# A change to a kernel

A Trainium2 kernel in Tile for eight cores. Each change is traced through the code before it is run; then its result is given, and at the end why.

## The inputs

From the reference program:

~~~python
kernel_name = 'mk_adaln_d1_jaxref_r4_e501ff'
_drawn_inputs = setup_float32
def setup_float32(seed: int=0):
    np.random.seed(seed)
    _w = jnp.asarray
    def _L0_attn_setup():
        import jax, jax.numpy as jnp
        import numpy as np
        N_HEAD = 16
        key = jax.random.key(0)
        k1, k2, k3 = jax.random.split(key, 3)
        B, T, C = (4, 512, 512)
        x = jax.random.normal(k1, (B, T, C), dtype=jnp.float32)
        W_attn = jax.random.normal(k2, (3 * C, C), dtype=jnp.float32) * 0.02
        W_proj = jax.random.normal(k3, (C, C), dtype=jnp.float32) * 0.02
        return {'x': x, 'W_attn': W_attn, 'W_proj': W_proj}
    _L0_attn_in = _L0_attn_setup()
    def _L0_ffn_setup():
        import jax, jax.numpy as jnp
        import numpy as np
        B, P = (32, 64)
        DIMS = [512, 1024, 1024, 512]
        key = jax.random.key(0)
        ks = jax.random.split(key, 7)
        def lin(k, fan_out, fan_in):
            s = 1.0 / np.sqrt(fan_in)
            return jax.random.uniform(k, (fan_out, fan_in), jnp.float32, -s, s)
        return {'classifier_input': jax.random.normal(ks[0], (B, P, DIMS[0]), jnp.float32), 'W1': lin(ks[1], DIMS[1], DIMS[0]), 'b1': jax.random.uniform(ks[2], (DIMS[1],), jnp.float32, -0.02, 0.02), 'W2': lin(ks[3], DIMS[2], DIMS[1]), 'b2': jax.random.uniform(ks[4], (DIMS[2],), jnp.float32, -0.02, 0.02), 'W3': lin(ks[5], DIMS[3], DIMS[2]), 'b3': jax.random.uniform(ks[6], (DIMS[3],), jnp.float32, -0.02, 0.02)}
    _L0_ffn_in = _L0_ffn_setup()
    _L0_c = _w((lambda *s: np.random.randn(*s).astype(np.float32) * 0.05)(8, 512))
    _L0_wmod = _w((lambda *s: np.random.randn(*s).astype(np.float32) * 0.05)(512, 6 * 512) * 512 ** (-0.5))
    _d = {'L0_attn_x': _L0_attn_in['x'], 'L0_attn_W_attn': _L0_attn_in['W_attn'], 'L0_attn_W_proj': _L0_attn_in['W_proj'], 'L0_ffn_W1': _L0_ffn_in['W1'], 'L0_ffn_b1': _L0_ffn_in['b1'], 'L0_ffn_W2': _L0_ffn_in['W2'], 'L0_ffn_b2': _L0_ffn_in['b2'], 'L0_ffn_W3': _L0_ffn_in['W3'], 'L0_ffn_b3': _L0_ffn_in['b3'], 'L0_c': _L0_c, 'L0_wmod': _L0_wmod}
    _x0 = _d['L0_attn_x']
    _d['L0_attn_x'] = jax.random.normal(jax.random.fold_in(jax.random.key(0), 1), (8, 512, 512), dtype=_x0.dtype)
    del _x0
    return _d
def setup_float32(seed=0):
    import zlib
    import numpy as np
    out = dict(_drawn_inputs(seed))
    spreads = {}
    factors = {'L0_attn_W_attn': 8.0,
     'L0_attn_W_proj': 8.0,
     'L0_ffn_W1': 10.56,
     'L0_ffn_b1': 64.0,
     'L0_ffn_b2': 64.0,
     'L0_ffn_b3': 63.723,
     'L0_ffn_W2': 2.973}
    for name, (base, spread) in spreads.items():
        noise = np.random.default_rng([zlib.crc32(name.encode()), seed]).standard_normal(out[name].shape)
        drawn = base * np.exp(spread * noise) if base else spread * noise
        out[name] = jnp.asarray(drawn.astype(out[name].dtype))
    for name, factor in factors.items():
        out[name] = (out[name] * factor).astype(out[name].dtype)
    return out
def setup_inputs():
    return {k: jnp.asarray(v).astype(jnp.bfloat16) for k, v in setup_float32(0).items()}
~~~

## The kernel

This version passes the check below.

~~~python
import concourse.bass as bass
import concourse.tile as tile
from concourse import mybir
from concourse.libnrt import PhysicalAddress, TRN2_NUM_CORES_PER_NODE
from concourse.replica_groups import (
    get_dma_mask_from_physical,
    logical_to_physical_core_id,
)
F32 = mybir.dt.float32
BF16 = mybir.dt.bfloat16
ALU = mybir.AluOpType
ACT = mybir.ActivationFunctionType
AX = mybir.AxisListType
ENG = mybir.EngineType
P = 128
BATCH = ("core_a", "core_b", "hbm")
NG = {0: 4, 1: 2, 2: 1, 3: 1}
SCALE = float(32.0 ** -0.5)
GAP = object()
WARM = True
def input_shard_spec():
    return {
        "L0_attn_x": (BATCH, None, None),
        "L0_c": (BATCH, None),
    }
def rank0_route(arm):
    node, rank = arm.pa.node_id, arm.logical % 8
    mine = arm.logical % TRN2_NUM_CORES_PER_NODE
    phys0 = logical_to_physical_core_id(mine - rank, node)
    me = logical_to_physical_core_id(mine, node)
    target = PhysicalAddress.from_phys(phys0, node_id=node)
    mask = get_dma_mask_from_physical(me, phys0)
    return rank, target.pnc, target.rid, mask
def kernel(tc, ins, outs):
    nc = tc.nc
    x = ins["L0_attn_x"][0]
    c = ins["L0_c"]
    wat, wpr = ins["L0_attn_W_attn"], ins["L0_attn_W_proj"]
    w1, w2, w3 = ins["L0_ffn_W1"], ins["L0_ffn_W2"], ins["L0_ffn_W3"]
    b1, b2, b3 = ins["L0_ffn_b1"], ins["L0_ffn_b2"], ins["L0_ffn_b3"]
    wmod = ins["L0_wmod"]
    out = outs[0]
    V, S, G, T = nc.vector, nc.scalar, nc.gpsimd, nc.tensor
    from contextlib import ExitStack
    with ExitStack() as ctx:
        cp = ctx.enter_context(tc.sbuf_pool(name="const", bufs=1))
        wk = ctx.enter_context(tc.sbuf_pool(name="work", bufs=2))
        ps = ctx.enter_context(tc.psum_pool(name="ps", bufs=5))
        pg = ctx.enter_context(tc.psum_pool(name="pg", bufs=3))
        S.preload_act_table_set("natural_log_exp_and_others")
        x_sb = cp.tile([P, 4, 512], BF16, name="x_sb")
        c_sb = cp.tile([P, 4], BF16, name="c_sb")
        S.dma_start(out=c_sb[:], in_=c[0, :].rearrange("(k p) -> p k", p=P))
        for i in range(4):
            nc.sync.dma_start(out=x_sb[:, i, :], in_=x[i * P:(i + 1) * P, :])
        wm = cp.tile([P, 4, 3072], BF16, name="wm")
        wmr = wmod.rearrange("(k p) j -> p k j", p=P)
        for j in (0, 512):
            nc.sync.dma_start(out=wm[:, :, j:j + 512], in_=wmr[:, :, j:j + 512])
        waT = cp.tile([P, 4, 1536], BF16, name="waT")
        wpT = cp.tile([P, 4, 512], BF16, name="wpT")
        w1T = cp.tile([P, 4, 1024], BF16, name="w1T")
        w2T = cp.tile([P, 8, 1024], BF16, name="w2T")
        w3T = cp.tile([P, 8, 512], BF16, name="w3T")
        for f0, f1 in ((0, 256), (512, 768), (1024, 1536), (256, 512), (768, 1024)):
            nc.sync.dma_start_transpose(out=waT[:, :, f0:f1], in_=wat[f0:f1, :])
        b_sb = cp.tile([20, P], BF16, name="b_sb")
        nc.sync.dma_start(out=b_sb[0:8, :], in_=b1.rearrange("(k p) -> k p", p=P))
        nc.sync.dma_start(out=b_sb[8:16, :], in_=b2.rearrange("(k p) -> k p", p=P))
        nc.sync.dma_start(out=b_sb[16:20, :], in_=b3.rearrange("(k p) -> k p", p=P))
        nc.sync.dma_start(out=wm[:, :, 1024:3072], in_=wmr[:, :, 1024:3072])
        nc.sync.dma_start_transpose(out=wpT[:], in_=wpr[:, :])
        for f in range(2):
            nc.sync.dma_start_transpose(
                out=w1T[:, :, f * 512:(f + 1) * 512], in_=w1[f * 512:(f + 1) * 512, :])
        for f in range(4):
            nc.sync.dma_start_transpose(
                out=w2T[:, :, f * 256:(f + 1) * 256], in_=w2[f * 256:(f + 1) * 256, :])
        for f in range(2):
            nc.sync.dma_start_transpose(
                out=w3T[:, :, f * 256:(f + 1) * 256], in_=w3[f * 256:(f + 1) * 256, :])
        ident = cp.tile([P, P], BF16, name="ident")
        G.memset(ident[:], 0.0)
        G.affine_select(out=ident[:], in_=ident[:], compare_op=ALU.not_equal, fill=1.0,
                        base=0, pattern=[[-1, P]], channel_multiplier=1)
        zero = cp.tile([P, 512], BF16, name="zero")
        V.memset(zero[:], 0.0)
        warm = ps.tile([P, 512], F32, name="warm", tag="s")
        for k in range(20):
            T.matmul(warm[:], lhsT=zero[:, 0:P], rhs=zero[:], start=True, stop=True)
        eps = cp.tile([P, 1], F32, name="eps")
        V.memset(eps[:], 1e-5)
        one = cp.tile([P, 1], F32, name="one")
        V.memset(one[:], 1.0)
        mhalf = cp.tile([P, 4], F32, name="mhalf")
        G.memset(mhalf[:], -0.5)
        ones = cp.tile([P, P], BF16, name="ones")
        V.memset(ones[:], 1.0)
        M = []
        for i in range(4):
            m = cp.tile([P, P], BF16, name=f"M{i}")
            V.memset(m[:], 0.0)
            M.append(m)
        ca = wk.tile([P, 4], F32, name="ca")
        S.activation(ca[:], c_sb[:], ACT.Abs)
        S.activation(ca[:], ca[:], ACT.Exp, scale=-1.0)
        S.activation(ca[:], ca[:], ACT.Ln, bias=one[:])
        th = wk.tile([P, 4], F32, name="th")
        V.scalar_tensor_tensor(out=th[:], in0=c_sb[:], scalar=0.0, in1=ca[:], op0=ALU.min, op1=ALU.subtract)
        S.activation(th[:], th[:], ACT.Exp)
        V.tensor_tensor(out=th[:], in0=th[:], in1=c_sb[:], op=ALU.mult)
        sc = cp.tile([P, 3, 4], BF16, name="sc")
        for q in range(3):
            V.tensor_copy(out=sc[:, q, :], in_=th[:])
            if q < 2:
                V.tensor_tensor(out=th[:], in0=th[:], in1=sc[:, q, :], op=ALU.subtract)
        md = cp.tile([P, 24], F32, name="md")
        def mod_cols(j0, j1):
            mp = pg.tile([P, j1 - j0, 3], F32, name="mp", tag="g")
            for j in range(j0, j1):
                for k in range(4):
                    T.matmul(mp[:, j - j0, :], lhsT=wm[:, k, j * P:(j + 1) * P],
                             rhs=sc[:, :, k], start=(k == 0), stop=(k == 3))
            V.tensor_reduce(out=md[:, j0:j1], in_=mp[:], axis=AX.X, op=ALU.add)
        def layernorm(src, dst, w):
            n = len(src)
            st = wk.tile([P, n, 6], F32, name="st" + w)
            mv = wk.tile([P, n, 2], F32, name="mv" + w)
            for k in range(n):
                V.bn_stats(out=st[:, k, :], in_=src[k])
                V.bn_aggr(out=mv[:, k, :], in_=st[:, k, :])
            rs = wk.tile([P, n], F32, name="rs" + w)
            S.activation(rs[:], mv[:, :, 1], ACT.Ln, bias=eps[:])
            S.activation(rs[:], rs[:], ACT.Exp, scale=-0.5)
            for k in range(n):
                V.tensor_scalar(out=dst[k], in0=src[k], scalar1=mv[:, k, 0:1], scalar2=rs[:, k:k + 1],
                                op0=ALU.subtract, op1=ALU.mult)
        xn = cp.tile([P, 4, 512], BF16, name="xn")
        for i in (0, 2):
            layernorm([x_sb[:, i, :], x_sb[:, i + 1, :]], [xn[:, i, :], xn[:, i + 1, :]], "1")
        mod_cols(0, 8)
        V.tensor_scalar(out=md[:, 4:8], in0=md[:, 4:8], scalar1=1.0, scalar2=None, op0=ALU.add)
        h1T = cp.tile([P, 4, 512], BF16, name="h1T")
        for ct in range(4):
            tp = ps.tile([P, 512], BF16, name="tp", tag="s")
            for i in range(4):
                T.transpose(tp[:, i * P:(i + 1) * P], xn[:, i, ct * P:(ct + 1) * P], ident[:])
            if ct % 2:
                S.activation(h1T[:, ct, :], tp[:], ACT.Identity, bias=md[:, ct:ct + 1], scale=md[:, 4 + ct:5 + ct])
            else:
                V.tensor_scalar(out=h1T[:, ct, :], in0=tp[:], scalar1=md[:, 4 + ct:5 + ct],
                                scalar2=md[:, ct:ct + 1], op0=ALU.mult, op1=ALU.add)
        maskn = cp.tile([P, P], BF16, name="maskn")
        G.memset(maskn[:], 0.0)
        G.affine_select(out=maskn[:], in_=maskn[:], compare_op=ALU.is_ge, fill=-1e30,
                        base=0, pattern=[[-1, P]], channel_multiplier=1)
        maskT = cp.tile([P, P], BF16, name="maskT")
        G.memset(maskT[:], 0.0)
        G.affine_select(out=maskT[:], in_=maskT[:], compare_op=ALU.is_ge, fill=-1e30,
                        base=0, pattern=[[1, P]], channel_multiplier=-1)
        sel4 = cp.tile([P, 4], BF16, name="sel4")
        G.memset(sel4[:], 0.0)
        for r in range(4):
            G.affine_select(out=sel4[:], in_=sel4[:], compare_op=ALU.not_equal, fill=-1.0,
                            base=-32 * r, pattern=[[-1, 4]], channel_multiplier=1)
        sel = cp.tile([P, 4, P], BF16, name="sel")
        G.tensor_copy(out=sel[:], in_=sel4[:, :, None].to_broadcast([P, 4, P]))
        QT = cp.tile([P, 4, 512], BF16, name="QT")
        KT = cp.tile([P, 4, 512], BF16, name="KT")
        vsb = cp.tile([P, 4, 512], BF16, name="vsb")
        def qk(g):
            for ft, dst in ((g, QT), (4 + g, KT)):
                qp = pg.tile([P, 512], F32, name="qp", tag="g")
                for ct in range(4):
                    T.matmul(qp[:], lhsT=waT[:, ct, ft * P:(ft + 1) * P], rhs=h1T[:, ct, :],
                             start=(ct == 0), stop=(ct == 3))
                    if ct < 3:
                        yield 0.27
                evac(dst[:, g, :], qp[:])
                yield 0.27
        def vproj(i):
            vp = pg.tile([P, 512], F32, name="vp", tag="g")
            for ct in range(4):
                T.matmul(vp[:], lhsT=h1T[:, ct, i * P:(i + 1) * P], rhs=waT[:, ct, 1024:1536],
                         start=(ct == 0), stop=(ct == 3))
                if ct < 3:
                    yield 0.27
            evac(vsb[:, i, :], vp[:])
            yield 0.27
        flip = [0]
        traced = set()
        def evac(dst, src):
            flip[0] ^= 1
            if flip[0]:
                S.activation(dst, src, ACT.Copy)
            else:
                V.tensor_copy(out=dst, in_=src)
        gb_sb = cp.tile([P, 3, 512], BF16, name="gb_sb")
        bT = cp.tile([P, 20], F32, name="bT")
        b1T = cp.tile([P, 8], F32, name="b1T")
        def fold_gates():
            bp = pg.tile([P, 20], BF16, name="bp", tag="g")
            T.transpose(bp[:], b_sb[:], ident[0:20, 0:20])
            V.tensor_copy(out=bT[:], in_=bp[:])
            yield 0.1
            for half in (0, 1):
                mp = pg.tile([P, 8, 3], F32, name="mp", tag="g")
                j0 = 8 + 8 * half
                for j in range(j0, j0 + 8):
                    for k in range(4):
                        T.matmul(mp[:, j - j0, :], lhsT=wm[:, k, j * P:(j + 1) * P],
                                 rhs=sc[:, :, k], start=(k == 0), stop=(k == 3))
                    if j % 4 == 3:
                        yield 0.5
                V.tensor_reduce(out=md[:, j0:j0 + 8], in_=mp[:], axis=AX.X, op=ALU.add)
            yield GAP
            V.tensor_scalar(out=md[:, 16:20], in0=md[:, 16:20], scalar1=1.0, scalar2=None, op0=ALU.add)
            gate = cp.tile([P, 12], F32, name="gate")
            md2 = md[:, 8:24].rearrange("p (a b) -> p a b", b=4)[:, 0:4:3, :]
            ab = wk.tile([P, 2, 4], F32, name="ab")
            sg = wk.tile([P, 2, 4], F32, name="sg")
            V.tensor_scalar(out=ab[:], in0=md2, scalar1=-1.0, scalar2=0.25, op0=ALU.mult, op1=ALU.max)
            V.tensor_scalar(out=sg[:], in0=md2, scalar1=0.0, scalar2=2.0, op0=ALU.is_ge, op1=ALU.mult)
            V.tensor_tensor(out=ab[:], in0=ab[:], in1=md2, op=ALU.max)
            V.scalar_tensor_tensor(out=gate[:, 0:8].rearrange("p (a b) -> p a b", b=4), in0=sg[:], scalar=-1.0,
                                   in1=ab[:], op0=ALU.add, op1=ALU.mult)
            V.tensor_tensor(out=gate[:, 8:12], in0=gate[:, 4:8], in1=bT[:, 16:20], op=ALU.mult)
            yield GAP
            dgs = []
            for q in range(3):
                for ct in range(4):
                    dg = wk.tile([P, P], BF16, name="dg", bufs=12)
                    V.tensor_scalar(out=dg[:], in0=ident[:], scalar1=gate[:, q * 4 + ct:q * 4 + ct + 1], scalar2=None, op0=ALU.mult)
                    dgs.append(dg)
                yield GAP
            for q in range(3):
                gp = pg.tile([P, 512], F32, name="gp", tag="g")
                for ct in range(4):
                    T.matmul(gp[:, ct * P:(ct + 1) * P], lhsT=ones[:], rhs=dgs[q * 4 + ct][:], start=True, stop=True)
                S.activation(gb_sb[:, q, :], gp[:], ACT.Copy)
                yield 0.27
                yield GAP
            for ct in range(4):
                V.tensor_tensor(out=wpT[:, ct, :], in0=wpT[:, ct, :], in1=gb_sb[:, 0, :], op=ALU.mult)
            traced.add("gates")
        def fold_w1():
            while "gates" not in traced:
                yield GAP
            sbr = wk.tile([P, 4], BF16, name="sbr")
            V.tensor_copy(out=sbr[:], in_=md[:, 12:16])
            for k in range(2):
                yield GAP
            b1p = pg.tile([P, 8], F32, name="b1p", tag="g")
            for ft in range(8):
                for ct in range(4):
                    T.matmul(b1p[:, ft:ft + 1], lhsT=w1T[:, ct, ft * P:(ft + 1) * P], rhs=sbr[:, ct:ct + 1],
                             start=(ct == 0), stop=(ct == 3))
                if ft % 4 == 3:
                    yield 0.5
            V.tensor_tensor(out=b1T[:], in0=b1p[:], in1=bT[:, 0:8], op=ALU.add)
            for ct in range(4):
                yield GAP
                V.tensor_scalar(out=w1T[:, ct, :], in0=w1T[:, ct, :], scalar1=md[:, 16 + ct:17 + ct], scalar2=None, op0=ALU.mult)
            for hh in range(2):
                G.tensor_tensor(out=w3T[:, hh * 4:hh * 4 + 4, :], in0=w3T[:, hh * 4:hh * 4 + 4, :],
                                in1=gb_sb[:, 1:2, :].to_broadcast([P, 4, 512]), op=ALU.mult)
            traced.add("w1")
        aT = [cp.tile([P, 4, P], BF16, name=f"aT{i}") for i in range(4)]
        def att_scores(i, g0, rs):
            ng = NG[i]
            tiles = {r: ps.tile([P, ng, (i + 1) * P], F32, name="sq", tag="s") for r in rs}
            for r in rs:
                T.matmul(tiles[r][:, :, i * P:(i + 1) * P], lhsT=ident[:], rhs=maskn[:, None, :].to_broadcast([P, ng, P]),
                         start=True, stop=False, skip_group_check=True)
            def products():
                for gi in range(ng):
                    for r in rs:
                        pr = slice(32 * r, 32 * r + 32)
                        T.matmul(tiles[r][:, gi, :], lhsT=QT[pr, g0 + gi, i * P:(i + 1) * P],
                                 rhs=KT[pr, g0 + gi, 0:(i + 1) * P], start=False, stop=(gi == ng - 1), skip_group_check=True)
            def maxima():
                for r in rs:
                    V.tensor_reduce(out=M[i][:, 32 * r + g0:32 * r + g0 + ng], in_=tiles[r][:], axis=AX.X, op=ALU.max)
            return products, maxima
        def scores_now(i, g0, rs):
            for stage in att_scores(i, g0, rs):
                stage()
        def att_max(i):
            mp = pg.tile([P, P], BF16, name="mtp", tag="g")
            T.transpose(mp[:], M[i][:], ident[:])
            mT = wk.tile([P, P], BF16, name="mT", bufs=3)
            V.tensor_copy(out=mT[:], in_=mp[:])
            return mT
        def att_probs(i, g0, mT, ahead=None):
            ng, n = NG[i], i + 1
            tiles = [ps.tile([P, ng, n, P], F32, name="sk", tag="s") for r in range(4)]
            for r in range(4):
                T.matmul(tiles[r][:, :, i, :], lhsT=ident[:], rhs=maskT[:, None, :].to_broadcast([P, ng, P]),
                         start=True, stop=False, skip_group_check=True)
            early = att_scores(*ahead) if ahead else ()
            if early:
                early[0]()
            for gi in range(ng):
                for j in range(n):
                    for r in range(4):
                        pr = slice(32 * r, 32 * r + 32)
                        T.matmul(tiles[r][:, gi, j, :], lhsT=KT[pr, g0 + gi, j * P:(j + 1) * P],
                                 rhs=QT[pr, g0 + gi, i * P:(i + 1) * P],
                                 start=False, stop=False, skip_group_check=True)
            for gi in range(ng):
                for r in range(4):
                    pr = slice(32 * r, 32 * r + 32)
                    T.matmul(tiles[r][:, gi, :, :], lhsT=sel[pr, g0 + gi, :],
                             rhs=mT[pr, None, :].to_broadcast([32, n, P]),
                             start=False, stop=(gi == ng - 1), skip_group_check=True)
            PT = wk.tile([P, 4, ng, n, P], BF16, name="PT")
            for r in range(4):
                S.activation(PT[:, r], tiles[r][:], ACT.Exp, scale=SCALE)
            if early:
                early[1]()
            return PT
        def att_out(i, g0, PT):
            ng, n = NG[i], i + 1
            nsub = min(ng, 2)
            last = []
            for s0 in range(0, ng, nsub):
                av = pg.tile([P, 2, nsub, P], F32, name="av", tag="g")
                for kind in (1, 0):
                    for gi in range(nsub):
                        for j in range(n):
                            for r in range(4):
                                h = (g0 + s0 + gi) * 4 + r
                                lhsT = ones[:, 0:32] if kind else vsb[:, j, h * 32:(h + 1) * 32]
                                T.matmul(av[32 * r:32 * r + 32, kind, gi, :], lhsT=lhsT,
                                         rhs=PT[:, r, s0 + gi, j, :], start=(j == 0), stop=(j == n - 1))
                rec = wk.tile([P, nsub, P], F32, name="rec")
                S.activation(rec[:], av[:, 1], ACT.Ln)
                S.activation(rec[:], rec[:], ACT.Exp, scale=-1.0)
                def mult(dst=aT[i][:, g0 + s0:g0 + s0 + nsub, :], av=av, rec=rec):
                    V.tensor_tensor(out=dst, in0=av[:, 0], in1=rec[:], op=ALU.mult)
                last.append(mult)
                if len(last) > 1:
                    last.pop(0)()
            return last
        res = cp.tile([P, 4, 512], BF16, name="res")
        land = cp.tile([P, 7, 4, 512], BF16, name="land")
        def tail(i):
            while "gates" not in traced:
                yield GAP
            yp = pg.tile([P, 512], F32, name="yp", tag="g")
            for ct in range(4):
                T.matmul(yp[:], lhsT=aT[i][:, ct, :], rhs=wpT[:, ct, :], start=(ct == 0), stop=(ct == 3))
            x1 = wk.tile([P, 512], BF16, name="x1", bufs=3)
            V.tensor_tensor(out=x1[:], in0=yp[:], in1=x_sb[:, i, :], op=ALU.add)
            st = wk.tile([P, 6], F32, name="st2", bufs=4)
            V.bn_stats(out=st[:], in_=x1[:])
            mv = wk.tile([P, 2], F32, name="mv2", bufs=4)
            V.bn_aggr(out=mv[:], in_=st[:])
            ve = wk.tile([P, 1], F32, name="ve2", bufs=4)
            V.tensor_scalar(out=ve[:], in0=mv[:, 1:2], scalar1=1e-5, scalar2=None, op0=ALU.add)
            rs = wk.tile([P, 1], F32, name="rs2", bufs=4)
            G.tensor_tensor(out=rs[:], in0=ve[:], in1=mhalf[:, 0:1], op=ALU.pow)
            xb = cp.tile([P, 512], F32, name=f"x1b{i}")
            G.tensor_tensor(out=xb[:], in0=x1[:], in1=gb_sb[:, 2, :], op=ALU.add)
            yield 1.05
            yield GAP
            yield GAP
            xn2 = wk.tile([P, 512], BF16, name="xn2", bufs=3)
            V.tensor_scalar(out=xn2[:], in0=x1[:], scalar1=mv[:, 0:1], scalar2=rs[:], op0=ALU.subtract, op1=ALU.mult)
            tp2 = pg.tile([P, 4, P], BF16, name="tp2", tag="g")
            for ct in range(4):
                T.transpose(tp2[:, ct, :], xn2[:, ct * P:(ct + 1) * P], ident[:])
            h2 = wk.tile([P, 4, P], BF16, name="h2", bufs=3)
            S.activation(h2[:], tp2[:], ACT.Copy)
            yield 0.27
            yield GAP
            while "w1" not in traced:
                yield GAP
            g1 = wk.tile([P, 8, P], BF16, name="g1", bufs=3)
            g2 = wk.tile([P, 8, P], BF16, name="g2", bufs=3)
            for w, nk, src, dst, bt, b0 in ((w1T, 4, h2, g1, b1T, 0), (w2T, 8, g1, g2, bT, 8)):
                for f0 in (0, 4):
                    fp = pg.tile([P, 4, P], F32, name="fp", tag="g")
                    for f in range(4):
                        for ct in range(nk):
                            T.matmul(fp[:, f, :], lhsT=w[:, ct, (f0 + f) * P:(f0 + f + 1) * P], rhs=src[:, ct, :],
                                     start=(ct == 0), stop=(ct == nk - 1))
                        if f < 3:
                            yield 0.07 * nk
                    for f in range(4):
                        d, sr = dst[:, f0 + f, :], fp[:, f, :]
                        bias = bt[:, b0 + f0 + f:b0 + f0 + f + 1]
                        if f0:
                            V.tensor_scalar(out=d, in0=sr, scalar1=bias, scalar2=0.0, op0=ALU.add, op1=ALU.max)
                        else:
                            S.activation(d, sr, ACT.Relu, bias=bias)
                    yield 0.07 * nk
                yield GAP
            op = pg.tile([P, 512], F32, name="op", tag="g")
            for ct in range(8):
                T.matmul(op[:], lhsT=g2[:, ct, :], rhs=w3T[:, ct, :], start=(ct == 0), stop=(ct == 7))
                if ct < 7:
                    yield 0.27
            V.tensor_tensor(out=res[:, i, :], in0=op[:], in1=xb[:], op=ALU.add)
            yield 0.27
        queue = []
        def fill(budget):
            for gen in list(queue):
                while budget > 0:
                    c = next(gen, None)
                    if c is None:
                        queue.remove(gen)
                    if c is None or c is GAP:
                        break
                    budget -= c
                if budget <= 0:
                    if gen in queue:
                        queue.remove(gen)
                        queue.insert(0, gen)
                    break
            if budget > 0.2 and WARM:
                wt = pg.tile([P, 512], F32, name="wt", tag="g")
                for k in range(int(budget / 0.2)):
                    T.matmul(wt[:], lhsT=zero[:, 0:P], rhs=zero[:], start=True, stop=True)
        def run(gen):
            for _ in gen:
                pass
        steps = [(i, g0) for i in (3, 2, 1, 0) for g0 in range(0, 4, NG[i])]
        need = {g: qk(g) for g in (2, 3)}
        vs = [vproj(i) for i in range(4)]
        queue.extend(vs + [need[2], need[3], fold_gates(), fold_w1()])
        with tc.manual_schedule(engines={ENG.PE, ENG.Activation, ENG.DVE}):
            run(qk(0))
            scores_now(*steps[0], range(4))
            run(qk(1))
            done = []
            for n, st in enumerate(steps):
                nxt = steps[n + 1] if n + 1 < len(steps) else None
                if nxt and nxt[0] == 3 and nxt[1] in need:
                    run(need[nxt[1]])
                mT = att_max(st[0])
                for f in done:
                    f()
                PT = att_probs(*st, mT, (*nxt, (0,)) if nxt else None)
                if n and st[1] == 0:
                    queue.append(tail(steps[n - 1][0]))
                fill(0.6)
                if nxt:
                    scores_now(*nxt, (1,))
                    fill(0.5)
                    scores_now(*nxt, (2, 3))
                if n == 0:
                    for gen in vs:
                        run(gen)
                done = att_out(*st, PT)
                if nxt:
                    fill(0.4)
            for f in done:
                f()
            queue.append(tail(steps[-1][0]))
            live = list(queue)
            while live:
                for gen in list(live):
                    while True:
                        c = next(gen, None)
                        if c is None:
                            live.remove(gen)
                        if c is None or c is GAP:
                            break
        with tc.collective(replica_groups=[list(range(8))], shared_outs=[land[:]], sems=4) as cc:
            for arm in tc.SwitchCoreId([ENG.Pool, ENG.SP]):
                rank, pnc, rid, mask = rank0_route(arm)
                if rank:
                    for i in range(4):
                        cc.remote_dma(land[:, rank - 1, i, :], res[:, i, :], remote_sem=cc.sems[i],
                                      pid=pnc, routing_id=rid, dma_engine_mask=mask)
                else:
                    cc.wait_entry_barrier(synchronizes=[land[:]])
                    total = 0
                    for r in range(1, 8):
                        src = logical_to_physical_core_id((arm.logical % TRN2_NUM_CORES_PER_NODE) + r, arm.pa.node_id)
                        me = logical_to_physical_core_id(arm.logical % TRN2_NUM_CORES_PER_NODE, arm.pa.node_id)
                        total += get_dma_mask_from_physical(src, me).bit_count()
                    for i in range(4):
                        nc.sync.dma_start(out=out[0, i * P:(i + 1) * P, :], in_=res[:, i, :])
                    for i in range(4):
                        cc.wait_inc(cc.sems[i], total, acquire=[land[:, :, i, :]])
                        nc.sync.dma_start(
                            out=out[1:8, i * P:(i + 1) * P, :].rearrange("b p o -> p b o"), in_=land[:, :, i, :])
~~~

## The check

Each version is built for the chip and then run in the instruction-level simulator with its race detector on. The run must end, and the outputs must be finite and agree with the reference within bounds. A version can fail by a data race, a semaphore race, a deadlock, NaN or inf, wrong values, a read of memory that it has not written, or a refusal by the build. The simulator fills memory that was never written with NaN and refuses most reads of bytes that still belong to an earlier tile. Tile gives a tile its slot at its first write; tiles of one tag take their slots in the order in which the code first writes them, while other ready work may be reordered; a deadlock over slots is found when the kernel is built. The race detector takes semaphore waits and drains, with what follows from them, as order. Queue order serves between TensorE's matmuls and transposes, except in the row-tile case below; on another engine it does not order a compute instruction's write after an earlier compute instruction's read, whatever the distance. It also counts as data races, when nothing orders them, two engines on one PSUM bank and 32-partition quadrant, reads included; two matmuls from different row tiles of one tiling mode into one bank and quadrant; and two Pool instructions in which different Q7 cores both read or both write the same 16 partitions, the cores being counted from each operand's start partition. A wait on an engine's compute instruction covers its earlier compute instructions. Most reads of SBUF or PSUM bytes last written under another tensor's name are refused, padding included.

## Change 1, to the kernel above

~~~diff
--- before.py
+++ after.py
@@ -17,7 +17,8 @@
 NG = {0: 4, 1: 2, 2: 1, 3: 1}
 SCALE = float(32.0 ** -0.5)
 GAP = object()
-WARM = True
+WARM = False
+FILL = (0.9, 0.7, 0.8)
 def input_shard_spec():
     return {
         "L0_attn_x": (BATCH, None, None),
@@ -189,9 +190,16 @@
             yield 0.27
         flip = [0]
         traced = set()
+        looping = []
+        held = [None]
+        def dve(fn):
+            if held[0] is None:
+                fn()
+            else:
+                held[0].append(fn)
         def evac(dst, src):
             flip[0] ^= 1
-            if flip[0]:
+            if flip[0] or looping:
                 S.activation(dst, src, ACT.Copy)
             else:
                 V.tensor_copy(out=dst, in_=src)
@@ -199,10 +207,6 @@
         bT = cp.tile([P, 20], F32, name="bT")
         b1T = cp.tile([P, 8], F32, name="b1T")
         def fold_gates():
-            bp = pg.tile([P, 20], BF16, name="bp", tag="g")
-            T.transpose(bp[:], b_sb[:], ident[0:20, 0:20])
-            V.tensor_copy(out=bT[:], in_=bp[:])
-            yield 0.1
             for half in (0, 1):
                 mp = pg.tile([P, 8, 3], F32, name="mp", tag="g")
                 j0 = 8 + 8 * half
@@ -210,57 +214,75 @@
                     for k in range(4):
                         T.matmul(mp[:, j - j0, :], lhsT=wm[:, k, j * P:(j + 1) * P],
                                  rhs=sc[:, :, k], start=(k == 0), stop=(k == 3))
-                    if j % 4 == 3:
+                    if j % 4 == 3 and j - j0 < 7:
                         yield 0.5
-                V.tensor_reduce(out=md[:, j0:j0 + 8], in_=mp[:], axis=AX.X, op=ALU.add)
-            yield GAP
-            V.tensor_scalar(out=md[:, 16:20], in0=md[:, 16:20], scalar1=1.0, scalar2=None, op0=ALU.add)
+                dve(lambda: V.tensor_reduce(out=md[:, j0:j0 + 8], in_=mp[:], axis=AX.X, op=ALU.add))
+                yield 0.5
+            bp = pg.tile([P, 20], BF16, name="bp", tag="g")
+            T.transpose(bp[:], b_sb[:], ident[0:20, 0:20])
             gate = cp.tile([P, 12], F32, name="gate")
             md2 = md[:, 8:24].rearrange("p (a b) -> p a b", b=4)[:, 0:4:3, :]
             ab = wk.tile([P, 2, 4], F32, name="ab")
             sg = wk.tile([P, 2, 4], F32, name="sg")
-            V.tensor_scalar(out=ab[:], in0=md2, scalar1=-1.0, scalar2=0.25, op0=ALU.mult, op1=ALU.max)
-            V.tensor_scalar(out=sg[:], in0=md2, scalar1=0.0, scalar2=2.0, op0=ALU.is_ge, op1=ALU.mult)
-            V.tensor_tensor(out=ab[:], in0=ab[:], in1=md2, op=ALU.max)
-            V.scalar_tensor_tensor(out=gate[:, 0:8].rearrange("p (a b) -> p a b", b=4), in0=sg[:], scalar=-1.0,
-                                   in1=ab[:], op0=ALU.add, op1=ALU.mult)
-            V.tensor_tensor(out=gate[:, 8:12], in0=gate[:, 4:8], in1=bT[:, 16:20], op=ALU.mult)
-            yield GAP
-            dgs = []
-            for q in range(3):
+            dgs = [wk.tile([P, P], BF16, name="dg", bufs=12) for k in range(12)]
+            def gates():
+                V.tensor_copy(out=bT[:], in_=bp[:])
+                V.tensor_scalar(out=ab[:], in0=md2, scalar1=-1.0, scalar2=0.25, op0=ALU.mult, op1=ALU.max)
+                V.tensor_scalar(out=sg[:], in0=md2, scalar1=0.0, scalar2=2.0, op0=ALU.is_ge, op1=ALU.mult)
+                V.tensor_tensor(out=ab[:], in0=ab[:], in1=md2, op=ALU.max)
+                V.tensor_scalar(out=md[:, 16:20], in0=md[:, 16:20], scalar1=1.0, scalar2=None, op0=ALU.add)
+                V.scalar_tensor_tensor(out=gate[:, 0:8].rearrange("p (a b) -> p a b", b=4), in0=sg[:], scalar=-1.0,
+                                       in1=ab[:], op0=ALU.add, op1=ALU.mult)
+                V.tensor_tensor(out=gate[:, 8:12], in0=gate[:, 4:8], in1=bT[:, 16:20], op=ALU.mult)
+            def diag(q):
                 for ct in range(4):
-                    dg = wk.tile([P, P], BF16, name="dg", bufs=12)
-                    V.tensor_scalar(out=dg[:], in0=ident[:], scalar1=gate[:, q * 4 + ct:q * 4 + ct + 1], scalar2=None, op0=ALU.mult)
-                    dgs.append(dg)
-                yield GAP
+                    V.tensor_scalar(out=dgs[q * 4 + ct][:], in0=ident[:], scalar1=gate[:, q * 4 + ct:q * 4 + ct + 1],
+                                    scalar2=None, op0=ALU.mult)
+            dve(gates)
+            yield GAP
+            traced.add("mod")
+            dve(lambda: diag(0))
+            yield GAP
+            dve(lambda: diag(1))
+            yield GAP
+            dve(lambda: diag(2))
+            yield GAP
             for q in range(3):
                 gp = pg.tile([P, 512], F32, name="gp", tag="g")
                 for ct in range(4):
                     T.matmul(gp[:, ct * P:(ct + 1) * P], lhsT=ones[:], rhs=dgs[q * 4 + ct][:], start=True, stop=True)
                 S.activation(gb_sb[:, q, :], gp[:], ACT.Copy)
                 yield 0.27
-                yield GAP
-            for ct in range(4):
-                V.tensor_tensor(out=wpT[:, ct, :], in0=wpT[:, ct, :], in1=gb_sb[:, 0, :], op=ALU.mult)
+            def fold_wp():
+                for ct in range(4):
+                    V.tensor_tensor(out=wpT[:, ct, :], in0=wpT[:, ct, :], in1=gb_sb[:, 0, :], op=ALU.mult)
+            yield GAP
+            dve(fold_wp)
+            yield GAP
             traced.add("gates")
         def fold_w1():
-            while "gates" not in traced:
+            while "mod" not in traced:
                 yield GAP
             sbr = wk.tile([P, 4], BF16, name="sbr")
-            V.tensor_copy(out=sbr[:], in_=md[:, 12:16])
-            for k in range(2):
-                yield GAP
+            dve(lambda: V.tensor_copy(out=sbr[:], in_=md[:, 12:16]))
+            yield GAP
             b1p = pg.tile([P, 8], F32, name="b1p", tag="g")
             for ft in range(8):
                 for ct in range(4):
                     T.matmul(b1p[:, ft:ft + 1], lhsT=w1T[:, ct, ft * P:(ft + 1) * P], rhs=sbr[:, ct:ct + 1],
                              start=(ct == 0), stop=(ct == 3))
-                if ft % 4 == 3:
+                if ft == 3:
                     yield 0.5
-            V.tensor_tensor(out=b1T[:], in0=b1p[:], in1=bT[:, 0:8], op=ALU.add)
-            for ct in range(4):
+            def add_b1():
+                V.tensor_tensor(out=b1T[:], in0=b1p[:], in1=bT[:, 0:8], op=ALU.add)
+            def scale_w1(ct):
+                V.tensor_scalar(out=w1T[:, ct, :], in0=w1T[:, ct, :], scalar1=md[:, 16 + ct:17 + ct], scalar2=None, op0=ALU.mult)
+            dve(add_b1)
+            yield 0.5
+            for ct in range(0, 4, 2):
                 yield GAP
-                V.tensor_scalar(out=w1T[:, ct, :], in0=w1T[:, ct, :], scalar1=md[:, 16 + ct:17 + ct], scalar2=None, op0=ALU.mult)
+                dve(lambda: [scale_w1(ct), scale_w1(ct + 1)])
+            yield GAP
             for hh in range(2):
                 G.tensor_tensor(out=w3T[:, hh * 4:hh * 4 + 4, :], in0=w3T[:, hh * 4:hh * 4 + 4, :],
                                 in1=gb_sb[:, 1:2, :].to_broadcast([P, 4, 512]), op=ALU.mult)
@@ -350,6 +372,8 @@
             yp = pg.tile([P, 512], F32, name="yp", tag="g")
             for ct in range(4):
                 T.matmul(yp[:], lhsT=aT[i][:, ct, :], rhs=wpT[:, ct, :], start=(ct == 0), stop=(ct == 3))
+                yield 0.27
+            yield GAP
             x1 = wk.tile([P, 512], BF16, name="x1", bufs=3)
             V.tensor_tensor(out=x1[:], in0=yp[:], in1=x_sb[:, i, :], op=ALU.add)
             st = wk.tile([P, 6], F32, name="st2", bufs=4)
@@ -362,7 +386,6 @@
             G.tensor_tensor(out=rs[:], in0=ve[:], in1=mhalf[:, 0:1], op=ALU.pow)
             xb = cp.tile([P, 512], F32, name=f"x1b{i}")
             G.tensor_tensor(out=xb[:], in0=x1[:], in1=gb_sb[:, 2, :], op=ALU.add)
-            yield 1.05
             yield GAP
             yield GAP
             xn2 = wk.tile([P, 512], BF16, name="xn2", bufs=3)
@@ -387,13 +410,18 @@
                                      start=(ct == 0), stop=(ct == nk - 1))
                         if f < 3:
                             yield 0.07 * nk
-                    for f in range(4):
-                        d, sr = dst[:, f0 + f, :], fp[:, f, :]
-                        bias = bt[:, b0 + f0 + f:b0 + f0 + f + 1]
-                        if f0:
-                            V.tensor_scalar(out=d, in0=sr, scalar1=bias, scalar2=0.0, op0=ALU.add, op1=ALU.max)
-                        else:
-                            S.activation(d, sr, ACT.Relu, bias=bias)
+                    def relus(f0=f0, fp=fp, dst=dst, bt=bt, b0=b0):
+                        for f in range(4):
+                            d, sr = dst[:, f0 + f, :], fp[:, f, :]
+                            bias = bt[:, b0 + f0 + f:b0 + f0 + f + 1]
+                            if f0:
+                                V.tensor_scalar(out=d, in0=sr, scalar1=bias, scalar2=0.0, op0=ALU.add, op1=ALU.max)
+                            else:
+                                S.activation(d, sr, ACT.Relu, bias=bias)
+                    if f0:
+                        dve(relus)
+                    else:
+                        relus()
                     yield 0.07 * nk
                 yield GAP
             op = pg.tile([P, 512], F32, name="op", tag="g")
@@ -401,7 +429,7 @@
                 T.matmul(op[:], lhsT=g2[:, ct, :], rhs=w3T[:, ct, :], start=(ct == 0), stop=(ct == 7))
                 if ct < 7:
                     yield 0.27
-            V.tensor_tensor(out=res[:, i, :], in0=op[:], in1=xb[:], op=ALU.add)
+            dve(lambda: V.tensor_tensor(out=res[:, i, :], in0=op[:], in1=xb[:], op=ALU.add))
             yield 0.27
         queue = []
         def fill(budget):
@@ -428,33 +456,36 @@
         steps = [(i, g0) for i in (3, 2, 1, 0) for g0 in range(0, 4, NG[i])]
         need = {g: qk(g) for g in (2, 3)}
         vs = [vproj(i) for i in range(4)]
-        queue.extend(vs + [need[2], need[3], fold_gates(), fold_w1()])
+        queue.extend(vs + [need[2], fold_gates(), need[3], fold_w1()])
         with tc.manual_schedule(engines={ENG.PE, ENG.Activation, ENG.DVE}):
             run(qk(0))
             scores_now(*steps[0], range(4))
             run(qk(1))
             done = []
+            looping.append(1)
             for n, st in enumerate(steps):
                 nxt = steps[n + 1] if n + 1 < len(steps) else None
                 if nxt and nxt[0] == 3 and nxt[1] in need:
                     run(need[nxt[1]])
                 mT = att_max(st[0])
-                for f in done:
+                put_off, held[0] = held[0] or [], None
+                for f in done + put_off:
                     f()
                 PT = att_probs(*st, mT, (*nxt, (0,)) if nxt else None)
                 if n and st[1] == 0:
                     queue.append(tail(steps[n - 1][0]))
-                fill(0.6)
+                fill(FILL[0])
                 if nxt:
                     scores_now(*nxt, (1,))
-                    fill(0.5)
+                    fill(FILL[1])
                     scores_now(*nxt, (2, 3))
                 if n == 0:
                     for gen in vs:
                         run(gen)
                 done = att_out(*st, PT)
                 if nxt:
-                    fill(0.4)
+                    held[0] = []
+                    fill(FILL[2])
             for f in done:
                 f()
             queue.append(tail(steps[-1][0]))
~~~

### Trace

1. The diff, hunk by hunk.
- `WARM = False`: no `wt` filler tiles. `FILL = (0.9, 0.7, 0.8)` replaces budgets 0.6, 0.5, 0.4.
- `looping`, `held`, `dve(fn)`: DVE work may be put in a list. `evac` uses ACT only once `looping` is filled.
- `fold_gates`: `bp` moves after the `md` reduces; the gate, diagonal and `wpT` work goes through `dve`. Touches tag "g", `md`, `bT`, `gate`, `dgs`, `gb_sb`, `wpT`.
- `fold_w1`: starts on "mod"; touches `sbr`, `b1p`, `b1T`, `w1T`, `w3T`.
- `tail`: four yields of 0.27 and a GAP between the `yp` matmuls and their reader; `yield 1.05` goes; the f0=4 relus and the `res` add go through `dve`.
- Queue order: `fold_gates()` before `need[3]`.
- Main loop: held work is traced after `att_max` and `done`; `held[0] = []` before the third fill.

2. Late binding. Could `dve(lambda: V.tensor_reduce(out=md[:, j0:j0 + 8], in_=mp[:]...` run with the second half's `mp`? Only if it is held. Budgets by hand:
- n=0: fill 0.9 takes `vs[0]` to its fourth yield. Fill 0.7 takes three yields of `vs[1]`; all of `vs` are then run. The held fill takes three yields of `need[2]`.
- n=1: `run(need[2])`. Fill 0.9: `fold_gates` half 0, 0.5 and 0.5, reduce traced at once. Fill 0.7: half 1 likewise, at once. Held fill: `bp` transpose, `gates` held, GAP; then `need[3]` takes 0.53, 0.26, -0.01.

Both reduces run unheld, so `j0` and `mp` are right.

3. Gate order. n=2 flushes `gates` after `att_max`; only then do "mod", `diag(0)` and `sbr` follow. Fill 0.7 traces `diag(1)`, the `b1p` matmuls on unscaled `w1T`, and `add_b1`, whose `bT` was written by `gates`. The held fill holds `diag(2)`, flushed in n=3 before the `gp` matmuls. The `md` add to columns 16:20 does not touch `md2`, which takes 8:12 and 20:24. In n=3 `scale_w1` runs unheld with ct=0, then ct=2; `fold_wp` is unheld; `w3T` is scaled after `gb_sb`. The queue is empty at the end of n=3. Values stand here.

4. Held relus and readers. `relus` binds its loop values by defaults. After the f0=4 call come `yield 0.07 * nk` and `yield GAP`, so the next matmuls on `g1` or `g2` are traced in a later fill, after the flush. The `res` lambda reads names that never change again in that generator. After the loop `held[0]` is None, since the last step has no `nxt`. No work is lost.

5. PSUM slots of tag "g": `bufs=3`. Which tiles have their last reader traced after the next `att_max`? The last `av` always does: `mult` sits in `done`, traced after `mT = att_max(st[0])`. At the end of n=1, `bp` does too. `need[3]`'s two `qp` tiles pass in turn through the third slot (their evacs are on ACT, traced before `att_max`), then `mtp` takes it. Three slots suffice there, as long as slots come from the free ones. Rotation would already block the passing kernel, whose `av`, `qp`, `qp`, `mtp` come in that order.

6. Now the tail of i=3, called A.
- n=4: fill 0.9 takes four `yp` yields (0.63, 0.36, 0.09, -0.18). Fill 0.7: GAP. Held fill: `x1` reads `yp`, GAP.
- n=5: fill 0.9: GAP. Fill 0.7: `tp2`, `h2`, 0.27, GAP. Held fill: first `fp`, 0.52, 0.24, -0.04. Live: `av`, `fp`; one slot left for `mtp`.
- n=6: fill 0.9 ends that `fp` and takes three yields of the next; fill 0.7 ends it, then GAP. Held fill: w2's `fp`, 0.24, -0.32. Live: `av`, `fp`.
- n=7: fill 0.9 ends it (0.34, -0.22). Fill 0.7: second `fp`, 0.14, -0.42. Held fill: 0.24, then `relus` held, -0.32. Live: `av`, `fp`; `mtp` still has the third slot.

7. n=8, step (1, 0). `att_max`, `done`, and the held relus are traced. The tail of i=2, called B, is queued: [A, B].
- Fill 0.9: A yields GAP. B writes `yp`: 0.63, 0.36, 0.09, -0.18. B goes to the front; `yp` has no reader yet.
- Fill 0.7: B resumes and yields the new GAP that stands before `x1`; `yp` still unread. A writes `op`: 0.43, 0.16, -0.11, so ct 0 to 2. A goes to the front.
- `att_out`: `ng` is 2, `nsub` is 2, one `av`; its `mult` remains in `last`. It takes the third slot.
- Held fill 0.8: A first: ct 3, 4, 5 give 0.53, 0.26, -0.01. The `if budget <= 0` branch breaks out before B is visited.

At the end of n=8, `yp` is unread, `op` has ct 6 and 7 and its reader still to come, and `av` waits for `mult`.

8. n=9: `att_max(1)` writes `mp = pg.tile([P, P], BF16, name="mtp", tag="g")` by `T.transpose`. Is any of the three slots free by then? `yp`'s reader `V.tensor_tensor(out=x1[:], ...)` comes in a fill of n=9. `op`'s remaining matmuls and its reader come in those fills too. `av`'s `mult` is traced right after `att_max`, but on DVE, behind `V.tensor_copy(out=mT[:], in_=mp[:])`, which reads the transpose. `tc.manual_schedule` names PE, Activation and DVE, so those queues keep the traced order. The transpose waits for a slot; the nearest release stands behind the transpose's own reader. The cycle is closed. Padding offers no escape: the Trainium skill's PSUM page gives 8 banks per partition, and pools of 5 and 3 use them all.

9. Other places. `dgs` has 12 tiles in 12 bufs. `ab`, `sg` and `sbr` are allocated once each. ACT and DVE operands keep legal spaces, and GpSimd gets no PSUM operand. No new semaphore is touched.

10. Forecast: the late-bound lambdas close by the budget trace, and the held relus by the GAP. The fault met first is the slot cycle at n=9: `yp`, `op` and `av` hold all three "g" slots when `mtp` needs one. It follows from fixed budgets, so every build meets it, as a deadlock before any run.

Verdict before the run: it deadlocks (chance of passing: 4 in 100).

### Result

The version deadlocked.

~~~text
concourse.bass_interp.DeadlockException: Deadlock detected!
Tile mtp_1508 (needed by I-1509, InstMatmult from kernel.py::312) is waiting for a slot of tag 'g' of pool 'pg' (bufs=3); all of that tag's slots are held by av_1469, op_1455, yp_1445.
If the tiles on a line above must be live at the same time, raise bufs= for their tag or give some of them another tag.
Core 0, ins I-1511, InstTensorCopy from kernel.py::314 deadlocked waiting for instruction I-1509, InstMatmult from kernel.py::312 to complete in instruction I-1511
Core 0, ins I-1512, InstTensorTensor from kernel.py::362 deadlocked waiting for instruction I-1511, InstTensorCopy from kernel.py::314 to start in instruction I-1512
Core 0, ins I-1517, InstMatmult from kernel.py::320 deadlocked waiting for instruction I-1509, InstMatmult from kernel.py::312 to start in instruction I-1517
Core 0, ins I-1518, InstMatmult from kernel.py::320 deadlocked waiting for instruction I-1517, InstMatmult from kernel.py::320 to start in instruction I-1518
Core 0, ins I-1519, InstMatmult from kernel.py::320 deadlocked waiting for instruction I-1518, InstMatmult from kernel.py::320 to start in instruction I-1519
Core 0, ins I-1522, InstMatmult from kernel.py::295 deadlocked waiting for instruction I-1520, InstMatmult from kernel.py::320 to start in instruction I-1522
Core 0, ins I-1523, InstMatmult from kernel.py::301 deadlocked waiting for instruction I-1520, InstMatmult from kernel.py::320 to start in instruction I-1523
Core 0, ins I-1523, InstMatmult from kernel.py::301 deadlocked waiting for instruction I-1522, InstMatmult from kernel.py::295 to start in instruction I-1523
Core 0, ins I-1524, InstMatmult from kernel.py::301 deadlocked waiting for instruction I-1520, InstMatmult from /o
~~~

## Trying a fix

Steps 7 and 8 found it: mtp_1508 lacks a slot behind yp_1445, op_1455 and av_1469, and I-1512, the mult that frees av, stands behind copy I-1511. Only that mult needs no later matmul, so it must be traced before att_max; held work may stay after.

~~~diff
--- before.py
+++ after.py
@@ -468,7 +468,9 @@
                 if nxt and nxt[0] == 3 and nxt[1] in need:
                     run(need[nxt[1]])
+                for f in done:
+                    f()
                 mT = att_max(st[0])
                 put_off, held[0] = held[0] or [], None
-                for f in done + put_off:
+                for f in put_off:
                     f()
                 PT = att_probs(*st, mT, (*nxt, (0,)) if nxt else None)
~~~

The mult needs only av and rec, both traced earlier, so av's slot reaches mtp at n=9. Fill 0.9 then finishes op and reads yp. At n=10 no tile is suspended at att_max. In the final loop two yp tiles wait at the GAP while the third slot serves B's tiles in turn, and their readers follow. Budgets are unchanged, so late binding stays safe. The remaining risk is a fault in values or a race that the build stop hid. Chance of passing: 88 in 100.

The patched version passed the check.

The pass confirms that tracing `mult` before `att_max` cures the deadlock; no value fault or race showed in the simulator, and the patched version was not run on a chip. It gives up the `mT` copy's place ahead of `mult` on DVE. "Only that mult needs no later matmul" is false: `yp` already has its four matmuls, and its reader is merely traced later. Hence "must" is too strong: reading `yp` earlier would also free a slot at n=9.

## Why change 1 failed

The rule comes from the message: a tile waits until a slot of its tag is free, and a release traced behind the waiting tile's own reader on the same ordered engine cannot supply one. Before the change nothing was yielded between the `yp` matmuls and `V.tensor_tensor(out=x1[:], in0=yp[:], ...)`, so no `yp` outlived a fill unread.

On a chip. The build stops while the instructions are being ordered, so no program exists and nothing reaches a chip.

The trace in hindsight. Step 7 decided it, by carrying the budgets through n=8; step 8 closed the cycle at `mtp`. Recounted, the budgets of steps 2, 3, 6 and 7 agree with the code. The condition left in step 5, that a waiting tile may take any free slot of its tag, is borne out by where the build stopped: in strict rotation the `mtp` of n=1, coming after `av`, `qp` and `qp`, would already have waited for `av`. The patched version keeps the held relus, the late-bound lambdas and all the budgets, so its pass supports steps 2 to 4 in the simulator.

To carry over. When a yield is put between the write of a pool's tile and its reader in interleaved generators, count by budget which tiles of that tag are still unread where the main loop next allocates from it. Check also whether the reader that would free a slot is queued behind the new tile's own reader.
